# A change to a kernel

A Trainium2 kernel in raw Bass. Each change is traced through the code before it is run; then its result is given, and at the end why.

## The inputs

From the reference program:

~~~python
kernel_name = 'mk_lm_tower_d1_tok_ids512_r4_5c5a82'
~~~

The reference program's inputs, by name, type and shape:

~~~text
x: int32 [16, 512]
L0_tok_W: float32 [128, 50257]
L0_attn_W1: float32 [128, 10]
L0_attn_W2: float32 [10, 128]
L0_ffn_router_w1: float32 [128, 128]
L0_ffn_router_b1: float32 [128]
L0_ffn_router_w2: float32 [8, 128]
L0_ffn_router_b2: float32 [8]
L0_ffn_norm_s_w: float32 [128]
L0_ffn_norm_s_b: float32 [128]
L0_ffn_norm_t_w: float32 [128]
L0_ffn_norm_t_b: float32 [128]
L0_ffn_sp_in_w: float32 [4, 384, 128]
L0_ffn_sp_in_b: float32 [4, 384]
L0_ffn_sp_out_w: float32 [4, 128, 128]
L0_ffn_sp_out_b: float32 [4, 128]
L0_ffn_tq_w: float32 [4, 128, 128]
L0_ffn_tq_b: float32 [4, 128]
L0_ffn_tk_w: float32 [4, 128, 128]
L0_ffn_tk_b: float32 [4, 128]
L0_ffn_tv_w: float32 [4, 128, 128]
L0_ffn_tv_b: float32 [4, 128]
L0_ffn_tp_w: float32 [4, 128, 128]
L0_ffn_tp_b: float32 [4, 128]
L0_ffn_cross_in_w: float32 [384, 128]
L0_ffn_cross_in_b: float32 [384]
L0_ffn_cross_out_w: float32 [128, 128]
L0_ffn_cross_out_b: float32 [128]
L0_ffn_norm_mlp_w: float32 [128]
L0_ffn_norm_mlp_b: float32 [128]
L0_ffn_mlp_w1: float32 [512, 128]
L0_ffn_mlp_b1: float32 [512]
L0_ffn_mlp_w2: float32 [128, 512]
L0_ffn_mlp_b2: float32 [128]
~~~

## The kernel

This version passes the check below. Parts that the changes do not touch are left out, as marked.

~~~python
from contextlib import ExitStack
import concourse.bass as bass
from concourse import mybir
ALU = mybir.AluOpType
ACT = mybir.ActivationFunctionType
AX_X = mybir.AxisListType.X
F32 = mybir.dt.float32
BF16 = mybir.dt.bfloat16
I32 = mybir.dt.int32
U32 = mybir.dt.uint32
P = 128
B, T = 16, 512
NB = T // P
H, HD = 8, 16
K = 4
F = 4 * P
NPART = 3
# ... lines 18 to 23 stand in the diff
EPS = 1e-5
SCALE = HD ** -0.5
SCALE_D = 512.0 ** -0.5
# ... lines 27 to 51 stand in the diff
    return not isinstance(b, int) or 0 <= b < B
def desk_count(i):
    n = 3
    for j in range(i):
        n += sum(exists(j + DESK_BATCH[u]) for s in DESK for u in s)
    return n
DESK_FIRST = desk_count(STEADY[0])
DESK_USES = sum(len(s) for s in DESK)
def desk_use(name, b):
    if name[0] in "qkv" and name[1] == "S" and isinstance(b, int) and b == 0:
        return "qkv".index(name[0])
    i = b - DESK_BATCH[name]
    order = [u for s in DESK for u in s]
    at = order.index(name)
    if isinstance(i, int):
        return desk_count(i) + sum(exists(i + DESK_BATCH[u]) for u in order[:at])
    return DESK_FIRST + DESK_USES * (i - STEADY[0]) + at
def unit_no(kind, b):
    if kind == "C":
        return 3 * B - 1 if isinstance(b, int) and b == B - 1 else 3 * b + 4
    if isinstance(b, int) and b == 0:
        return "ST".index(kind)
    return 3 * b - 1 + "ST".index(kind)
def ring_place(kind, b, n, ring):
    steady = {"S": -1, "T": 0, "C": 4}
    u = unit_no(kind, b) if isinstance(b, int) else steady[kind] % 3
    assert 3 * TILES % ring == 0
    return (TILES * u + n) % ring
def at_least(eng, sem, value):
    if not isinstance(value, int) or value > 0:
        eng.wait_ge(sem, value)
def program(nc, x_ids, table, w12, router_w1, router_b1, router_w2, router_b2, norms, s_in, s_out, t_in, t_out,
            c_in, c_out, c_bias, mlp_w1, mlp_b1, mlp_w2, mlp_b2, out):
    out_v = out.rearrange("b (n p) d -> b p n d", p=P)
    with ExitStack() as ctx:
        ident = ctx.enter_context(nc.sbuf_tensor("ident", [P, P], F32))
        low = ctx.enter_context(nc.sbuf_tensor("low", [P, 1], F32))
        high = ctx.enter_context(nc.sbuf_tensor("high", [P, 1], F32))
        eps_t = ctx.enter_context(nc.sbuf_tensor("eps_t", [P, NB], F32))
        minus_half = ctx.enter_context(nc.sbuf_tensor("minus_half", [P, NB], F32))
        norm_cols = ctx.enter_context(nc.sbuf_tensor("norm_cols", [P, 6], F32))
        expert = ctx.enter_context(nc.sbuf_tensor("expert", [1, 2 * B], I32))
        X = ctx.enter_context(nc.sbuf_tensor("X", [P, B * NB, P + 2], F32))
        xhatT = ctx.enter_context(nc.sbuf_tensor("xhatT", [P, B, T], F32))
        psum = ctx.enter_context(nc.psum_tensor("psum", [P, 8, 512], F32))
        scrap = ctx.enter_context(nc.sbuf_tensor("scrap", [1, 1], F32))
        shared = (scrap, ident, low, high, eps_t, minus_half, norm_cols, expert, X, xhatT, psum)
# ... lines 99 to 111 left out
def pair_of(b, odd):
    return b // 2 if isinstance(b, int) else (b - odd) // 2
# ... lines 114 to 117 left out
def embed_and_mix(nc, shared, x_ids, table, w12, router_w1, router_b1, router_w2, router_b2, norms, out_v):
    scrap, ident, low, high, eps_t, minus_half, norm_cols, expert, X, xhatT, psum = shared
    with ExitStack() as ctx:
        def sb(name, shape, dt=F32):
            return ctx.enter_context(nc.sbuf_tensor(name, shape, dt))
        def sem(name):
            return ctx.enter_context(nc.semaphore(name))
# ... lines 125 to 147 left out
        parts = sb("parts", [64, NPART, B, T], BF16)
        qsd = sb("qsd", [P, B, T], BF16)
        ksd = sb("ksd", [P, B, T], BF16)
        mx = sb("mx", [P, B * NB])
        ng = sb("ng", [B * NB // 2, 2, P])
        ng_r = sb("ng_r", [B * NB // 2, 2, P])
        ng_p = sb("ng_p", [B * NB // 2, 2, NPART, P], BF16)
# ... lines 155 to 178 left out
        reduced = sem("reduced")
        max_turned = sem("max_turned")
        neg_step = sem("neg_step")
        rows_in = [sem("rows_in0"), sem("rows_in1")]
# ... lines 183 to 203 left out
        with nc.Block() as block:
            @block.sync
            def _(sp):
# ... lines 207 to 213 left out
                def stack(pair):
                    at_least(sp, stacked, 16 * 2 * NPROD * pair)
                    sp.wait_ge(lr_lo, 2 * pair + 2)
                    both = bass.ds(2 * pair, 2)
                    for g in range(NPROD):
                        sp.dma_start(qsd[HD * g:HD * g + HD, both, :], parts[0:HD, Q_PARTS[g], both, :])\
                            .then_inc(stacked, 16)
                        sp.dma_start(ksd[HD * g:HD * g + HD, both, :], parts[32:32 + HD, K_PARTS[g], both, :])\
                            .then_inc(stacked, 16)
# ... lines 223 to 225 left out
                for half in range(2):
                    sp.wait_ge(neg_step, 5 * half + 5)
                    for k in range(NPART):
                        sp.dma_start(qsd[RA + k:RA + k + 1, B // 2 * half:B // 2 * half + B // 2, :]
                                     .rearrange("o b (n t) -> o (b n) t", t=P), ng_p[:, half, k, :])\
                            .then_inc(rows_in[half], 16)
# ... lines 232 to 240 left out
            def _(pool):
# ... lines 242 to 268 left out
                def root(stats, var, done, number, mv, vare, rstd, used=None):
# ... lines 270 to 275 left out
                    nc.gpsimd.tensor_tensor(rstd, vare[:], minus_half[:], ALU.pow).then_inc(done, 1)
# ... lines 277 to 283 left out
            def _(dve):
# ... lines 285 to 293 left out
                def normalise(to, source, mv, rstd, done):
# ... lines 295 to 297 left out
                    last.then_inc(done, 1)
# ... lines 299 to 305 left out
                def negate(half):
                    dve.wait_ge(max_turned, half + 1)
                    nc.vector.tensor_scalar(ng[:, half, :], psum[0:B * NB // 2, MAXIMA, 0:P], -1.0, None, ALU.mult)\
                        .then_inc(neg_step, 1)
                    dve.wait_ge(neg_step, 5 * half + 1)
                    nc.vector.tensor_copy(ng_p[:, half, 0, :], ng[:, half, :]).then_inc(neg_step, 1)
                    dve.wait_ge(neg_step, 5 * half + 2)
                    nc.vector.tensor_tensor(ng_r[:, half, :], ng[:, half, :], ng_p[:, half, 0, :], ALU.subtract)\
                        .then_inc(neg_step, 1)
                    dve.wait_ge(neg_step, 5 * half + 3)
                    nc.vector.tensor_copy(ng_p[:, half, 1, :], ng_r[:, half, :]).then_inc(neg_step, 1)
                    dve.wait_ge(neg_step, 5 * half + 4)
                    nc.vector.tensor_tensor(ng_p[:, half, 2, :], ng_r[:, half, :], ng_p[:, half, 1, :], ALU.subtract)\
                        .then_inc(neg_step, 1)
                def first_norm(b, odd):
# ... lines 321 to 326 left out
                    if exists(b - MAX_LAG):
                        for k in range(2):
                            dve.wait_ge(scored, 2 * (b - MAX_LAG) + k + 1)
                            nc.vector.tensor_reduce(mx[:, bass.ds(NB * (b - MAX_LAG) + 2 * k, 2)],
                                                    psum[:, 2 * k:2 * k + 2, :], AX_X, ALU.max).then_inc(reduced, 1)
# ... lines 332 to 339 left out
                    if exists(b - 1):
                        dve.wait_ge(lr_hi, b)
                        nc.vector.tensor_tensor(rem[:, bass.ds(b - 1, 1), :].rearrange("p o t -> p (o t)"),
                                                psum[0:64, LR, :],
                                                parts[:, 0, bass.ds(b - 1, 1), :].rearrange("p o t -> p (o t)"),
                                                ALU.subtract).then_inc(lr_rem, 1)
                halves_of_pairs(dve, first_norm, (MAX_LAG + 1) // 2, B // 2, (B + MAX_LAG + 1) // 2)
                negate(1)
                def second_norms(b, odd):
# ... lines 349 to 362 left out
                    if exists(b - 2):
                        dve.wait_ge(rstd3, b - 1)
                        at_least(dve, xh_ready, b - 2)
                        nc.vector.scalar_tensor_tensor(out=shift3[:], in0=mv3[:, :, 0], scalar=-1.0, in1=rstd3_t[:],
                                                       op0=ALU.mult, op1=ALU.mult).then_inc(shift_ready, 1)
# ... lines 368 to 383 left out
                nc.vector.tensor_reduce(rsc[:, 0:1], rl[:], AX_X, ALU.max).then_inc(r_dve, 1)
                dve.wait_ge(r_dve, 3)
                nc.vector.tensor_scalar(rsc[:, 1:2], rsc[:, 0:1], -1.0, None, ALU.mult).then_inc(r_dve, 1)
# ... lines 387 to 389 left out
                nc.vector.tensor_scalar(rl[:], rex[:], rsc[:, 3:4], None, ALU.mult).then_inc(r_dve, 1)
# ... lines 391 to 405 left out
            def _(act):
# ... lines 407 to 459 left out
            def _(pe):
                pe.wait_ge(consts, 2)
                pe.wait_ge(loaded, 16 * LOADS)
                def turn_maxima(half):
                    pe.wait_ge(reduced, B * half + B)
                    at_least(pe, neg_step, 5 * half)
                    nc.tensor.transpose(psum[0:B * NB // 2, MAXIMA, 0:P],
                                        mx[:, B * NB // 2 * half:B * NB // 2 * (half + 1)], ident[:])\
                        .then_inc(max_turned, 1)
                def factors(b, odd):
                    if isinstance(b, int) and b == HALF_AT:
                        turn_maxima(0)
                    if exists(b - SCORE_LAG):
                        c = b - SCORE_LAG
                        pe.wait_ge(stacked, 16 * 2 * NPROD * (pair_of(c, odd) + 1))
                        for n in range(NB):
                            if n % 2 == 0:
                                at_least(pe, reduced, 2 * c - 1 + n // 2)
                            last = nc.tensor.matmul(
                                psum[:, n, :], qsd[0:RA, bass.ds(c, 1), P * n:P * n + P].rearrange("p o t -> p (o t)"),
                                ksd[0:RA, bass.ds(c, 1), :].rearrange("p o t -> p (o t)"), start=True, stop=True)
                            if n % 2 == 1:
                                last.then_inc(scored, 1)
                    if exists(b):
                        pe.wait_ge(normed1, b + 1)
                        at_least(pe, xT_ready, b)
                        for n in range(NB):
                            last = nc.tensor.transpose(psum[:, TURN, P * n:P * n + P], xs[:, odd, n, :], ident[:])
# ... lines 488 to 493 left out
                turn_maxima(1)
# ... lines 495 to 512 left out
                def turn(b, odd):
# ... lines 514 to 520 left out
                    for n in range(NB):
                        last = nc.tensor.transpose(psum[:, TURN, P * n:P * n + P], xh[:, n, :], ident[:])
                    last.then_inc(turned2, 1)
                def mix_and_turn(b, odd):
                    if isinstance(b, int) and b == B // 2 - 3:
                        pe.wait_ge(rows_in[1], 16 * NPART)
# ... lines 527 to 532 left out
                pe.wait_ge(rows_in[0], 16 * NPART)
                pe.wait_ge(x_kept, B)
                pe.wait_ge(neg_step, 6)
# ... lines 536 to 542 left out
def attend(nc, shared, s_in, s_out, t_in, t_out, c_in, c_out, c_bias):
    scrap, ident, low, high, eps_t, minus_half, norm_cols, expert, X, xhatT, psum = shared
    with ExitStack() as ctx:
        def sb(name, shape, dt=F32):
            return ctx.enter_context(nc.sbuf_tensor(name, shape, dt))
        def sem(name):
            return ctx.enter_context(nc.semaphore(name))
        KINDS = "STC"
# ... lines 551 to 553 left out
        w_in = {k: sb(f"w_in_{k}", [P, IN_COLS]) for k in KINDS}
# ... lines 555 to 559 left out
        qs = {k: sb(f"qs_{k}", [P, H, T], BF16) for k in KINDS}
        ks = {k: sb(f"ks_{k}", [P, H, T], BF16) for k in KINDS}
        va = {k: sb(f"va_{k}", [P, NB, GQ, 4, 32]) for k in KINDS}
        mx = {k: sb(f"mx_{k}", [P, TILES]) for k in KINDS}
        xn = sb("xn", [P, T])
        xt = sb("xt", [P, T])
        scaled = sb("scaled", [P, T])
        xres = sb("xres", [P, T])
        t_outT = sb("t_outT", [P, T])
# ... lines 569 to 577 stand in the diff
        u_high = sb("u_high", [P, T])
        s_high = sb("s_high", [P, T])
        s_right = sb("s_right", [P, T])
        s_log = sb("s_log", [P, T])
        s_recip = sb("s_recip", [P, T])
        oT = sb("oT", [P, T])
# ... lines 584 to 589 left out
        s_outs_in, folded, fold_kept, fold_in = sem("s_outs_in"), sem("folded"), sem("fold_kept"), sem("fold_in")
        scaled_in = sem("scaled_in")
        affine_done = sem("affine_done")
        desk_full = sem("desk_full")
        desk_free = sem("desk_free")
        hi_done, rem_done, mid_done, lo_done = (sem(n) for n in ("hi_done", "rem_done", "mid_done", "lo_done"))
# ... lines 596 to 605 stand in the diff
        low_out = sem("low_out")
        high_out = sem("high_out")
        s_merged, u_merged = sem("s_merged"), sem("u_merged")
        swapped = sem("swapped")
        logged = sem("logged")
        recip = sem("recip2")
        o_ready = sem("o_ready")
        x_biased = sem("x_biased")
        LOGITS, SUMS, DESK_BANK = RL, RL + RC, RL + RC + 1
        desk = psum[:, DESK_BANK, :]
        sums = psum[:, SUMS, :]
        def affine_no(i, slot):
            if isinstance(i, int) and i == B:
                return 3 * (B - 1) + 2
            return 3 * i + 1 + slot if not isinstance(i, int) or i else 1 + slot
        def input_no(name, b):
            if name == "xres":
                return affine_no(b + 1, 0)
            if isinstance(b, int) and b == 0:
                return ("xn", "xt").index(name)
            return affine_no(b - 1, 1 + ("xn", "xt").index(name))
        def units(i, slot):
            return ((("T", i), ("S", i), ("C", i - 2), ("T", i - 1)),
                    (("C", i - 1), ("T", i), ("S", i), ("C", i - 2)),
                    (("S", i + 1), ("C", i - 1), ("T", i), ("S", i)))[slot]
        def before(kind, b):
            if kind == "T":
                return "S", b
            if kind == "C":
                return ("C", b - 1) if isinstance(b, int) and b == B - 1 else ("T", b + 1)
            if isinstance(b, int) and b < 2:
                return ("T", 0) if b else None
            return "C", b - 2
        def before_in_oT(kind, b):
            if kind == "C":
                return ("T", b + 1) if not isinstance(b, int) or b < B - 1 else ("C", b - 1)
            if isinstance(b, int) and b < 2:
# ... lines 643 to 646 left out
        def whole_loop(eng, slot_program):
            for i in range(STEADY[0]):
                for slot in range(3):
                    slot_program(i, slot)
            nc.disable_value_cache = True
            with eng.Fori(STEADY[0], STEADY[1]) as i:
                for slot in range(3):
                    slot_program(i, slot)
            nc.disable_value_cache = False
            for i in range(STEADY[1], LAST):
                for slot in range(3):
                    slot_program(i, slot)
        with nc.Block() as block:
            @block.sync
            def _(sp):
                def weights(kind, b, tile, packs, done, use):
                    if isinstance(b, int) and b >= B:
                        return
                    if not isinstance(b, int) or b >= 1:
                        sp.wait_ge(desk_free, desk_use(use, b - 1) + 1)
                    e = sp.value_load(expert[0:1, bass.ds(2 * b + "ST".index(kind), 1)], min_val=0, max_val=K - 1)
                    sp.dma_start(tile[:], packs[bass.ds(e, 1), :, :].rearrange("o p n -> p (o n)")).then_inc(done, 16)
                def fold(b):
                    if isinstance(b, int) and b >= B:
                        return
                    if not isinstance(b, int) or b >= 1:
# ... lines 673 to 709 stand in the diff
            def _(pool):
                def affine(to, b, norm, name):
                    number = input_no(name, b)
                    at_least(pool, affine_done, number)
                    w, s = (norm_cols[:, c:c + 1].broadcast_to([P, T]) for c in (2 * norm, 2 * norm + 1))
                    nc.gpsimd.tensor_tensor(scaled[:], xhatT[:, bass.ds(b, 1), :].rearrange("p o t -> p (o t)"), w,
# ... lines 716 to 725 stand in the diff
                            pk, pb = before(kind, b)
                            pool.wait_ge(stack_in[pk], 16 * 2 * NPROD * (pb + 1))
                        pool.sem_inc(split_seen, 1)
                        nc.gpsimd.tensor_copy(parts[c][:, 0, :], f32[c][:]).then_inc(hi_done, 1)
                        pool.wait_ge(hi_done, n + 1)
                        nc.gpsimd.tensor_tensor(rem[c][:], f32[c][:], parts[c][:, 0, :], ALU.subtract)\
                            .then_inc(rem_done, 1)
                        pool.wait_ge(rem_done, n + 1)
                        pool.sem_inc(split_seen, 1)
                        nc.gpsimd.tensor_copy(parts[c][:, 1, :], rem[c][:]).then_inc(mid_done, 1)
# ... lines 736 to 750 stand in the diff
                        affine(xres, i - 1, 1, "xres")
                    if slot == 1 and exists(i - 2):
                        xb = X[:, bass.ds(NB * (i - 2), NB), 0:P]
                        nc.gpsimd.tensor_tensor(xb, xb, ob[:].unsqueeze(1).broadcast_to([P, NB, P]), ALU.add)\
                            .then_inc(x_biased, 1)
                    if exists(bo):
                        u = unit_no(ko, bo)
                        pool.wait_ge(recip, u + 1)
                        pool.wait_ge(u_merged, u + 1)
                        if ko == "S":
                            if not isinstance(bo, int) or bo >= 1:
                                pool.wait_ge(desk_full, desk_use("qC", bo - 1) + 1)
                        elif before_in_oT(ko, bo):
                            pool.wait_ge(desk_full, desk_use("o" + before_in_oT(ko, bo)[0], before_in_oT(ko, bo)[1]) + 1)
                        nc.gpsimd.tensor_tensor((oT_S if ko == "S" else oT)[:], u_all[:], s_recip[:], ALU.mult)\
                            .then_inc(o_ready, 1)
                    if slot == 1 and exists(i + 1):
                        pool.wait_ge(desk_full, desk_use("vS", i) + 1)
                        affine(xn, i + 1, 0, "xn")
                    if slot == 2 and exists(i + 1):
                        pool.wait_ge(desk_full, desk_use("vT", i) + 1)
                        affine(xt, i + 1, 1, "xt")
                affine(xn, 0, 0, "xn")
                nc.gpsimd.memset(mask_row[:], 0.0)
                nc.gpsimd.memset(mask_col[:], 0.0)
# ... lines 776 to 782 stand in the diff
                nc.gpsimd.affine_select(out=mask_col[:], in_=mask_col[:], compare_op=ALU.is_ge, fill=NEG, base=0,
                                        pattern=[[1, P]], channel_multiplier=-1).then_inc(consts, 1)
                affine(xt, 0, 1, "xt")
                pool.wait_ge(w_fixed, 48)
                whole_loop(pool, slot_program)
            @block.vector
            def _(dve):
                nc.vector.memset(ks["S"][RA:P, :, :], 1.0)
                nc.vector.tensor_copy(ident_bf[:], ident[:])
                def reduce(kind, b, n):
# ... lines 793 to 815 stand in the diff
                    dve.wait_ge(desk_full, desk_use("v" + kind, b) + 1)
                    if not isinstance(b, int) or b >= 1:
                        dve.wait_ge(summed, 8 * (unit_no(kind, b - 1) + 1))
                    for g in range(GQ):
                        last = nc.vector.tensor_tensor(
                            va[kind][:, :, g, :, HD * g:HD * g + HD],
                            desk.rearrange("p (n g j d) -> p n g j d", n=NB, g=GQ, j=4)[:, :, g],
                            w_in[kind][:, W_BV + 64 * g:W_BV + 64 * g + 64].rearrange("p (j d) -> p j d", j=4)
                            .unsqueeze(1).broadcast_to([P, NB, 4, HD]), ALU.add)
                        if g == 0:
                            last.then_inc(v_ready[kind], 1)
                        else:
                            last.then_inc(desk_free, 1)
                def swap(kind, b):
                    u = unit_no(kind, b)
                    dve.wait_ge(s_merged, u + 1)
                    at_least(dve, logged, u)
                    settle(nc, scrap)
                    nc.vector.stream_shuffle(s_right[:], s_all[:], mask=list(range(HD, 32)) + list(range(HD)))\
                        .then_inc(swapped, 1)
                def slot_program(i, slot):
                    (kn, bn), (ka, ba), (kb, bb), (ko, bo) = units(i, slot)
# ... lines 838 to 845 stand in the diff
                            if n == SWAP_AT:
                                swap(ko, bo)
                            if n == KEEP_AT and ko == "T":
                                at = desk_use("oT", bo)
                                dve.wait_ge(desk_full, at + 1)
                                dve.wait_ge(affine_done, input_no("xres", bo) + 1)
                                if not isinstance(bo, int) or bo >= 1:
                                    dve.wait_ge(desk_full, desk_use("vC", bo - 1) + 1)
                                nc.vector.scalar_tensor_tensor(out=t_outT[:], in0=desk, scalar=w_out["T"][:, O_B:O_B + 1],
                                                               in1=xres[:], op0=ALU.add, op1=ALU.add)\
                                    .then_inc(desk_free, 1)
                            if n == KEEP_AT and ko == "C":
                                dve.wait_ge(desk_full, desk_use("oC", bo) + 1)
                                dve.wait_ge(x_biased, bo + 1)
                                xb = X[:, bass.ds(NB * bo, NB), 0:P]
                                nc.vector.tensor_tensor(xb, xb, desk.rearrange("p (n d) -> p n d", n=NB), ALU.add)\
                                    .then_inc(desk_free, 1)
                dve.wait_ge(ones_in, 1)
                values("S", 0)
                for k in KINDS:
                    if k != "S":
                        last = nc.vector.memset(ks[k][RA:P, :, :], 1.0)
# ... lines 868 to 876 left out
            def _(act):
                def project(kind, b, c):
                    if not exists(b):
                        return
                    n = 2 * unit_no(kind, b) + c
                    act.wait_ge(desk_full, desk_use("qk"[c] + kind, b) + 1)
                    at_least(act, rem_done, n - 1)
                    shift = w_fold[:, P:P + 1] if kind == "C" and c == 0 else w_in[kind][:, W_BQ + c:W_BQ + c + 1]
                    nc.scalar.activation(f32[c][:], desk, ACT.Identity, bias=shift)\
                        .then_inc(desk_free, 1)
                def exponential(kind, b, n):
                    u = unit_no(kind, b)
                    t0 = first_key(kind, n)
                    act.wait_ge(logits_in, TILES * u + n + 1)
                    if n % 4 == 0:
                        at_least(act, summed, 8 * u + n // 4 - 1)
                    nc.scalar.activation(probs[:, n // 4 % 2, n % 4, t0:T], psum[:, LOGITS + ring_place(kind, b, n, RC), t0:T], ACT.Exp,
                                         scale=SCALE).then_inc(exped, 1)
                def second_group(kind, b):
                    u = unit_no(kind, b)
# ... lines 897 to 900 left out
                def reciprocal(kind, b):
                    u = unit_no(kind, b)
# ... lines 903 to 907 left out
                def slot_program(i, slot):
                    (kn, bn), _, (kb, bb), (ko, bo) = units(i, slot)
                    for n in range(TILES):
                        if n == GROUP_2_AT and exists(bo):
                            second_group(ko, bo)
                        if n == RECIP_AT and exists(bo):
                            reciprocal(ko, bo)
                        for c in range(2):
                            if n == KEPT_AT[c]:
                                project(kn, bn, c)
                        if n == GROUP_1_AT and exists(bb):
                            u = unit_no(kb, bb)
# ... lines 920 to 924 left out
                        if n < LAG and exists(bo):
                            exponential(ko, bo, TILES - LAG + n)
                        if n >= LAG and exists(bb):
                            exponential(kb, bb, n - LAG)
# ... lines 929 to 931 left out
                project("S", 0, 0)
                project("S", 0, 1)
                whole_loop(act, slot_program)
            @block.tensor
            def _(pe):
                def project(kind, b, c, part):
                    if not exists(b):
                        return
                    source = {"S": xn, "T": xt, "C": t_outT if c else oT_S}[kind]
                    weight = w_fold if kind == "C" and c == 0 else w_in[kind]
                    use = desk_use("qkv"[c] + kind, b)
                    if part == 0:
                        at_least(pe, desk_free, use)
                        if kind == "C":
                            if c == 0:
                                pe.wait_ge(fold_in, 16 * b + 16)
                                pe.wait_ge(o_ready, unit_no("S", b) + 1)
                            else:
                                pe.wait_ge(desk_free, desk_use("oT", b) + 1)
                        elif c == 0:
                            pe.wait_ge(win_in[kind], 16 * b + 16)
                            pe.wait_ge(affine_done, input_no({"S": "xn", "T": "xt"}[kind], b) + 1)
                    width = T // PROJECT_PARTS[c]
                    at = slice(width * part, width * part + width)
                    if c < 2:
                        last = nc.tensor.matmul(desk[:, at], weight[:, P * c:P * c + P], source[:, at],
                                                start=True, stop=True)
                    else:
                        for n in range(width // P * part, width // P * (part + 1)):
                            last = nc.tensor.matmul(desk[:, P * n:P * n + P], source[:, P * n:P * n + P],
                                                    w_in[kind][:, W_V:W_V + P], start=True, stop=True)
                    if part == PROJECT_PARTS[c] - 1:
                        last.then_inc(desk_full, 1)
                def score(kind, b, n):
                    u = unit_no(kind, b)
                    if n == 0:
                        pe.wait_ge(stack_in[kind], 16 * 2 * NPROD * (b + 1))
                    at_least(pe, reduced, TILES * u + n - RL + 1)
                    hd, tb = n // NB, n % NB
                    keys = P * (tb + 1) if kind == "T" else T
                    last = nc.tensor.matmul(psum[:, ring_place(kind, b, n, RL), 0:keys], qs[kind][0:RA, hd, P * tb:P * tb + P],
                                            ks[kind][0:RA, hd, 0:keys], start=True, stop=True)
                    if kind == "T":
# ... lines 975 to 984 stand in the diff
                    last = nc.tensor.matmul(psum[:, bank, t0:T], ks[kind][0:RB, hd, P * s:P * s + P],
                                            qs[kind][0:RB, hd, t0:T], start=True, stop=True)
                    if kind == "T":
                        last = nc.tensor.matmul(psum[:, bank, t0:t0 + P], ident_bf[:], mask_col[:],
                                                start=False, stop=True, skip_group_check=True)
                    last.then_inc(logits_in, 1)
                def weigh(kind, b, q):
                    u = unit_no(kind, b)
                    g, s = q // NB, q % NB
                    pe.wait_ge(exped, TILES * u + 4 * q + 4)
                    if q == 0:
                        pe.wait_ge(v_ready[kind], b + 1)
                        pe.wait_ge(desk_free, desk_use("v" + kind, b) + 1)
# ... lines 998 to 1006 left out
                def output(kind, b, part):
                    u = unit_no(kind, b)
                    if part == 0:
                        pe.wait_ge(o_ready, u + 1)
                        pe.wait_ge(desk_free, desk_use("o" + kind, b))
# ... lines 1012 to 1014 left out
                    at = slice(width * part, width * part + width)
                    if kind == "C":
                        for n in range(width // P * part, width // P * (part + 1)):
                            last = nc.tensor.matmul(desk[:, P * n:P * n + P], oT[:, P * n:P * n + P],
                                                    w_out[kind][:, O_W:O_W + P], start=True, stop=True)
                    else:
                        last = nc.tensor.matmul(desk[:, at], w_out[kind][:, O_W:O_W + P], oT[:, at],
                                                start=True, stop=True)
                    if part == OUTPUT_PARTS - 1:
                        last.then_inc(desk_full, 1)
                def slot_program(i, slot):
                    (kn, bn), (ka, ba), (kb, bb), (ko, bo) = units(i, slot)
# ... lines 1027 to 1036 stand in the diff
                        if n < LAG and exists(bo):
                            logits(ko, bo, TILES - LAG + n)
                        if n >= LAG and exists(bb):
                            logits(kb, bb, n - LAG)
                        if n % 4 == WEIGH_AT:
                            q = (n - LAG) // 4 - 1
                            if q < 0 and exists(bo):
                                weigh(ko, bo, q + 8)
                            if q >= 0 and exists(bb):
                                weigh(kb, bb, q)
                        if 0 <= n - OUTPUT_AT < OUTPUT_PARTS and exists(bo) and ko != "S":
                            output(ko, bo, n - OUTPUT_AT)
                for c in range(3):
                    for part in range(PROJECT_PARTS[c]):
                        project("S", 0, c, part)
# ... lines 1052 to 1064 left out
def feed_forward(nc, shared, mlp_w1, mlp_b1, mlp_w2, mlp_b2, out_v):
    scrap, ident, low, high, eps_t, minus_half, norm_cols, expert, X, xhatT, psum = shared
    with ExitStack() as ctx:
        def sb(name, shape, dt=F32):
            return ctx.enter_context(nc.sbuf_tensor(name, shape, dt))
        def sem(name):
            return ctx.enter_context(nc.semaphore(name))
# ... lines 1072 to 1080 left out
        hT = sb("hT", [P, 2, T])
# ... lines 1082 to 1094 left out
        with nc.Block() as block:
            @block.sync
            def _(sp):
# ... lines 1098 to 1119 left out
            def _(pool):
                def sequence(b, odd):
# ... lines 1122 to 1126 left out
                    if exists(b - 4):
                        c = b - 4
                        if isinstance(c, int) and c == 0:
# ... lines 1130 to 1139 left out
            def _(dve):
# ... lines 1141 to 1163 left out
                def scale_shift(b, odd):
                    dve.wait_ge(turned, b + 1)
                    at_least(dve, up_done, F // P * (b - 1))
                    nc.vector.tensor_scalar(hT[:, odd, :], psum[:, TURN[odd], :], norm_cols[:, 4:5], norm_cols[:, 5:6],
                                            ALU.mult, ALU.add).then_inc(hT_ready, 1)
# ... lines 1169 to 1180 left out
            def _(act):
# ... lines 1182 to 1193 left out
            def _(pe):
# ... lines 1195 to 1223 left out
def kernel(**inputs):
# ... lines 1225 to 1228 left out
    rows = np.arange(P).reshape(GQ, 4, HD).transpose(1, 0, 2).reshape(P)
# ... lines 1230 to 1272 left out
~~~

## The check

Each version is built for the chip and then run in the instruction-level simulator with its race detector on. The run must end, and the outputs must be finite and agree with the reference within bounds. A version can fail by a data race, a semaphore race, a deadlock, NaN or inf, wrong values, a read of memory that it has not written, or a refusal by the build. The simulator fills memory that was never written with NaN and refuses most reads of bytes that still belong to an earlier tile.

## Change 1, to the kernel above

~~~diff
--- before.py
+++ after.py
@@ -18,6 +18,7 @@
 Q_PARTS = (0, 0, 0, 1, 1, 2)
 K_PARTS = (0, 1, 2, 0, 1, 0)
 NPROD = len(Q_PARTS)
+NEG_STEPS = 4
 RA = NPROD * HD
 RB = RA + NPART
 GQ = H // 4
@@ -27,25 +28,26 @@
 NEG = -1e30
 EXP_AND_LN = 6
 GELU_SET = 10
-TURN_AT, NEGATE_AT = 1, 1
-PROJECT_AT = (5, 8, 12)
-KEPT_AT = (6, 9)
+TURN_AT, KEEP_MAXIMA_AT = (19, 6), (18, 5)
+PROJECT_AT = (3, 9, 12)
+KEPT_AT = (4, 10)
 WEIGH_AT = 3
 VALUES_AT = 16
 GROUP_1_AT, GROUP_2_AT = 28, 12
-SWAP_AT, RECIP_AT = 17, 21
+SWAP_AT, RECIP_AT = 21, 23
 OUTPUT_AT, KEEP_AT = 29, 31
 PROJECT_PARTS, OUTPUT_PARTS = (1, 1, 4), 2
 LAG = 8
 TILES = H * NB
+HALF = TILES // 2
 RL, RC = 3, 3
 W_Q, W_K, W_V, W_BQ, W_BK, W_BV = 0, P, 2 * P, 3 * P, 3 * P + 1, 3 * P + 2
 IN_COLS = W_BV + P
 O_W, O_B = 0, P
 OUT_COLS = P + 1
-DESK = (("mC", "qT", "kT", "vT", "oT"), ("mS", "qC", "kC", "vC", "oC"), ("mT", "qS", "kS", "vS"))
-DESK_BATCH = {"mC": -2, "qT": 0, "kT": 0, "vT": 0, "oT": -1, "mS": 0, "qC": -1, "kC": -1, "vC": -1, "oC": -2,
-              "mT": 0, "qS": 1, "kS": 1, "vS": 1}
+DESK = (("qT", "mC", "kT", "vT", "hS", "oT"), ("qC", "mS", "kC", "vC", "hT", "oC"), ("qS", "mT", "kS", "vS", "hC"))
+DESK_BATCH = {"qT": 0, "mC": -2, "kT": 0, "vT": 0, "hS": 0, "oT": -1, "qC": -1, "mS": 0, "kC": -1, "vC": -1, "hT": 0,
+              "oC": -2, "qS": 1, "mT": 0, "kS": 1, "vS": 1, "hC": -1}
 STEADY = (2, B - 1)
 LAST = B + 2
 def exists(b):
@@ -569,9 +571,9 @@
         f32 = [sb(f"f32_{c}", [P, T]) for c in "qk"]
         rem = [sb(f"rem_{c}", [P, T]) for c in "qk"]
         parts = [sb(f"parts_{c}", [P, NPART, T], BF16) for c in "qk"]
-        ng = sb("ng2", [TILES, P])
-        ng_r = sb("ng2_r", [TILES, P])
-        ng_p = sb("ng2_p", [TILES, NPART, P], BF16)
+        ng = sb("ng2", [HALF, 2, P])
+        ng_r = sb("ng2_r", [HALF, 2, P])
+        ng_p = sb("ng2_p", [HALF, 2, NPART, P], BF16)
         probs = sb("probs2", [P, 2, 4, T])
         u_all = sb("u_all", [P, T])
         s_all = sb("s_all", [P, T])
@@ -596,10 +598,11 @@
         split_seen = sem("split_seen")
         v_ready = {k: sem(f"v_ready_{k}") for k in KINDS}
         stack_in = {k: sem(f"stack_in_{k}") for k in KINDS}
-        rows_in = {k: sem(f"rows_in_{k}") for k in KINDS}
+        rows_in = [{k: sem(f"rows_in_{k}_{half}") for k in KINDS} for half in range(2)]
         scored = sem("scored2")
         reduced = sem("reduced2")
-        neg_step = sem("neg_step2")
+        maxima_kept, neg_step = [sem("maxima_kept0"), sem("maxima_kept1")], [sem("neg_step0"), sem("neg_step1")]
+        maxima_seen = sem("maxima_seen")
         logits_in = sem("logits_in2")
         exped = sem("exped2")
         summed = sem("summed2")
@@ -673,37 +676,44 @@
                         sp.wait_ge(desk_free, desk_use("qC", b - 1) + 1)
                     e = sp.value_load(expert[0:1, bass.ds(2 * b, 1)], min_val=0, max_val=K - 1)
                     sp.dma_start(w_fold[:], folds[:, bass.ds(e, 1), :].rearrange("p o n -> p (o n)")).then_inc(fold_in, 16)
-                def stack(kind, b):
+                def stack(kind, b, c):
                     if exists(b):
-                        if not isinstance(b, int) or b >= 1:
+                        if c == 0 and (not isinstance(b, int) or b >= 1):
                             sp.wait_ge(logits_in, TILES * (unit_no(kind, b - 1) + 1))
-                        for c, (tile, order) in enumerate(((qs[kind], Q_PARTS), (ks[kind], K_PARTS))):
-                            for part, done in enumerate((hi_done, mid_done, lo_done)):
-                                sp.wait_ge(done, 2 * unit_no(kind, b) + c + 1)
-                                for g in range(NPROD):
-                                    if order[g] == part:
-                                        sp.dma_start(tile[HD * g:HD * g + HD, :, :],
-                                                     parts[c][:, part, :]).then_inc(stack_in[kind], 16)
+                        tile, order = ((qs[kind], Q_PARTS), (ks[kind], K_PARTS))[c]
+                        for part, done in enumerate((hi_done, mid_done, lo_done)):
+                            sp.wait_ge(done, 2 * unit_no(kind, b) + c + 1)
+                            for g in range(NPROD):
+                                if order[g] == part:
+                                    sp.dma_start(tile[HD * g:HD * g + HD, :, :],
+                                                 parts[c][:, part, :]).then_inc(stack_in[kind], 16)
+                def rows(kind, b, half):
+                    if not exists(b):
+                        return
+                    sp.wait_ge(neg_step[half], NEG_STEPS * (unit_no(kind, b) + 1))
+                    heads = slice(H // 2 * half, H // 2 * half + H // 2)
+                    for k in range(NPART):
+                        sp.dma_start(qs[kind][RA + k:RA + k + 1, heads, :].rearrange("o h (n t) -> o (h n) t", t=P),
+                                     ng_p[:, half, k, :]).then_inc(rows_in[half][kind], 16)
                 def slot_program(i, slot):
-                    (kn, bn), _, (kb, bb), _ = units(i, slot)
-                    if exists(bb):
-                        sp.wait_ge(neg_step, 5 * (unit_no(kb, bb) + 1))
-                        for k in range(NPART):
-                            sp.dma_start(qs[kb][RA + k:RA + k + 1, :, :].rearrange("o h (n t) -> o (h n) t", t=P),
-                                         ng_p[:, k, :]).then_inc(rows_in[kb], 16)
+                    (kn, bn), (ka, ba), (kb, bb), _ = units(i, slot)
                     if slot == 0:
                         weights("S", i + 1, w_in["S"], s_in, win_in["S"], "vS")
                     if slot == 1:
                         weights("T", i + 1, w_in["T"], t_in, win_in["T"], "vT")
                         weights("T", i, w_out["T"], t_out, wout_in, "oT")
                         fold(i)
-                    stack(kn, bn)
+                    stack(kn, bn, 0)
+                    rows(kb, bb, 1)
+                    stack(kn, bn, 1)
+                    rows(ka, ba, 0)
                 weights("S", 0, w_in["S"], s_in, win_in["S"], "vS")
                 weights("T", 0, w_in["T"], t_in, win_in["T"], "vT")
                 for tile, source in ((w_in["C"], c_in), (w_out["C"], c_out), (ob, c_bias)):
                     sp.dma_start(tile[:], source).then_inc(w_fixed, 16)
                 sp.dma_start(s_outs[:], s_out.rearrange("k p n -> p k n")).then_inc(s_outs_in, 16)
-                stack("S", 0)
+                stack("S", 0, 0)
+                stack("S", 0, 1)
                 sp.wait_ge(fold_kept, 2)
                 whole_loop(sp, slot_program)
             @block.gpsimd
@@ -716,10 +726,10 @@
                                             ALU.mult).then_inc(scaled_in, 1)
                     pool.wait_ge(scaled_in, number + 1)
                     nc.gpsimd.tensor_tensor(to[:], scaled[:], s, ALU.add).then_inc(affine_done, 1)
-                def split(kind, b):
+                def split(kind, b, *which):
                     if not exists(b):
                         return
-                    for c in range(2):
+                    for c in which:
                         n = 2 * unit_no(kind, b) + c
                         pool.wait_ge(desk_free, desk_use("qk"[c] + kind, b) + 1)
                         if before(kind, b):
@@ -736,15 +746,38 @@
                         pool.wait_ge(mid_done, n + 1)
                         nc.gpsimd.tensor_tensor(parts[c][:, 2, :], rem[c][:], parts[c][:, 1, :], ALU.subtract)\
                             .then_inc(lo_done, 1)
+                def split_maxima(kind, b, half):
+                    if not exists(b):
+                        return
+                    u = unit_no(kind, b)
+                    done, at = neg_step[half], NEG_STEPS * u
+                    pool.wait_ge(maxima_kept[half], u + 1)
+                    if before(kind, b):
+                        pk, pb = before(kind, b)
+                        pool.wait_ge(rows_in[half][pk], 16 * NPART * (pb + 1))
+                    pool.sem_inc(maxima_seen, 1)
+                    nc.gpsimd.tensor_copy(ng_p[:, half, 0, :], ng[:, half, :]).then_inc(done, 1)
+                    pool.wait_ge(done, at + 1)
+                    nc.gpsimd.tensor_tensor(ng_r[:, half, :], ng[:, half, :], ng_p[:, half, 0, :], ALU.subtract)\
+                        .then_inc(done, 1)
+                    pool.wait_ge(done, at + 2)
+                    pool.sem_inc(maxima_seen, 1)
+                    nc.gpsimd.tensor_copy(ng_p[:, half, 1, :], ng_r[:, half, :]).then_inc(done, 1)
+                    pool.wait_ge(done, at + 3)
+                    nc.gpsimd.tensor_tensor(ng_p[:, half, 2, :], ng_r[:, half, :], ng_p[:, half, 1, :], ALU.subtract)\
+                        .then_inc(done, 1)
                 def slot_program(i, slot):
-                    (kn, bn), _, _, (ko, bo) = units(i, slot)
-                    split(kn, bn)
+                    (kn, bn), (ka, ba), (kb, bb), (ko, bo) = units(i, slot)
+                    split(kn, bn, 0)
+                    split_maxima(kb, bb, 1)
+                    split(kn, bn, 1)
                     if exists(bo):
                         u = unit_no(ko, bo)
                         pool.wait_ge(high_out, u + 1)
                         pool.wait_ge(low_out, u + 1)
                         nc.gpsimd.tensor_tensor(s_all[:], s_all[:], s_high[:], ALU.add).then_inc(s_merged, 1)
                         nc.gpsimd.tensor_tensor(u_all[:], u_all[:], u_high[:], ALU.add).then_inc(u_merged, 1)
+                    split_maxima(ka, ba, 0)
                     if slot == 0 and exists(i - 1):
                         if not isinstance(i, int) or i >= 2:
                             pool.wait_ge(desk_free, desk_use("oT", i - 2) + 1)
@@ -776,7 +809,7 @@
                 for k in KINDS:
                     last = nc.gpsimd.memset(va[k][:], 1.0)
                 last.then_inc(ones_in, 1)
-                split("S", 0)
+                split("S", 0, 0, 1)
                 pool.wait_ge(ones_in, 1)
                 nc.gpsimd.affine_select(out=mask_row[:], in_=mask_row[:], compare_op=ALU.is_ge, fill=NEG, base=0,
                                         pattern=[[-1, P]], channel_multiplier=1).then_inc(consts, 1)
@@ -793,23 +826,17 @@
                     u = unit_no(kind, b)
                     dve.wait_ge(scored, TILES * u + n + 1)
                     last_key = P * (n % NB + 1) if kind == "T" else T
-                    nc.vector.tensor_reduce(mx[kind][:, n:n + 1], psum[:, ring_place(kind, b, n, RL), 0:last_key], AX_X, ALU.max)\
-                        .then_inc(reduced, 1)
-                def negate(kind, b):
+                    nc.vector.tensor_reduce(mx[kind][:, n:n + 1], psum[:, ring_place(kind, b, n, RL), 0:last_key], AX_X, ALU.max,
+                                            negate=True).then_inc(reduced, 1)
+                def keep_maxima(kind, b, half):
+                    if not exists(b):
+                        return
                     u = unit_no(kind, b)
-                    dve.wait_ge(desk_full, desk_use("m" + kind, b) + 1)
-                    nc.vector.tensor_scalar(ng[:], desk[0:TILES, 0:P], -1.0, None, ALU.mult).then_inc(desk_free, 1)
-                    dve.wait_ge(desk_free, desk_use("m" + kind, b) + 1)
-                    if before(kind, b):
-                        pk, pb = before(kind, b)
-                        dve.wait_ge(rows_in[pk], 16 * NPART * (pb + 1))
-                    nc.vector.tensor_copy(ng_p[:, 0, :], ng[:]).then_inc(neg_step, 1)
-                    dve.wait_ge(neg_step, 5 * u + 1)
-                    nc.vector.tensor_tensor(ng_r[:], ng[:], ng_p[:, 0, :], ALU.subtract).then_inc(neg_step, 1)
-                    dve.wait_ge(neg_step, 5 * u + 2)
-                    nc.vector.tensor_copy(ng_p[:, 1, :], ng_r[:]).then_inc(neg_step, 1)
-                    dve.wait_ge(neg_step, 5 * u + 3)
-                    nc.vector.tensor_tensor(ng_p[:, 2, :], ng_r[:], ng_p[:, 1, :], ALU.subtract).then_inc(neg_step, 2)
+                    use = desk_use("hm"[half] + kind, b)
+                    dve.wait_ge(desk_full, use + 1)
+                    at_least(dve, neg_step[half], NEG_STEPS * u)
+                    nc.vector.tensor_copy(ng[:, half, :], desk[0:HALF, 0:P]).then_inc(maxima_kept[half], 1)
+                    dve.sem_inc(desk_free, 1)
                 def values(kind, b):
                     if not exists(b):
                         return
@@ -838,8 +865,10 @@
                     for n in range(TILES):
                         if exists(ba):
                             reduce(ka, ba, n)
-                        if n == NEGATE_AT and exists(bb):
-                            negate(kb, bb)
+                        if n == KEEP_MAXIMA_AT[0]:
+                            keep_maxima(ka, ba, 0)
+                        if n == KEEP_MAXIMA_AT[1]:
+                            keep_maxima(kb, bb, 1)
                         if n == VALUES_AT:
                             values(kn, bn)
                         if exists(bo):
@@ -975,10 +1004,17 @@
                         last = nc.tensor.matmul(psum[:, ring_place(kind, b, n, RL), P * tb:keys], ident_bf[:], mask_row[:],
                                                 start=False, stop=True, skip_group_check=True)
                     last.then_inc(scored, 1)
+                def turn_maxima(kind, b, half):
+                    if not exists(b):
+                        return
+                    pe.wait_ge(reduced, TILES * unit_no(kind, b) + HALF * (half + 1))
+                    at_least(pe, desk_free, desk_use("hm"[half] + kind, b))
+                    nc.tensor.transpose(desk[0:HALF, 0:P], mx[kind][:, HALF * half:HALF * half + HALF], ident[:])\
+                        .then_inc(desk_full, 1)
                 def logits(kind, b, n):
                     u = unit_no(kind, b)
-                    if n == 0:
-                        pe.wait_ge(rows_in[kind], 16 * NPART * (b + 1))
+                    if n % HALF == 0:
+                        pe.wait_ge(rows_in[n // HALF][kind], 16 * NPART * (b + 1))
                     at_least(pe, exped, TILES * u + n - RC + 1)
                     hd, s, t0 = n // 16 * 4 + n % 4, n // 4 % NB, first_key(kind, n)
                     bank = LOGITS + ring_place(kind, b, n, RC)
@@ -1027,10 +1063,10 @@
                     for n in range(TILES):
                         if exists(ba):
                             score(ka, ba, n)
-                        if n == TURN_AT and exists(bb):
-                            pe.wait_ge(reduced, TILES * (unit_no(kb, bb) + 1))
-                            at_least(pe, desk_free, desk_use("m" + kb, bb))
-                            nc.tensor.transpose(desk[0:TILES, 0:P], mx[kb][:], ident[:]).then_inc(desk_full, 1)
+                        if n == TURN_AT[0]:
+                            turn_maxima(ka, ba, 0)
+                        if n == TURN_AT[1]:
+                            turn_maxima(kb, bb, 1)
                         for c in range(3):
                             if 0 <= n - PROJECT_AT[c] < PROJECT_PARTS[c]:
                                 project(kn, bn, c, n - PROJECT_AT[c])
~~~

### Trace

1. The diff in order.
 - Constants: `NEG_STEPS = 4`; new turn, keep, project, swap and reciprocal positions; `HALF = 16`; `DESK` gains `hS`, `hT`, `hC`, with `m*` between q and k.
 - `ng`, `ng_r`, `ng_p` become `[16, 2, ...]`.
 - Semaphores: `rows_in`, `maxima_kept`, `neg_step` per half; `maxima_seen`.
 - sync: `stack` is split by c; `rows` per half.
 - gpsimd: `split(..., *which)`; new `split_maxima`.
 - vector: `reduce` with `negate=True`; `negate` becomes `keep_maxima`, which ends in a standalone `dve.sem_inc(desk_free, 1)`.
 - tensor: `turn_maxima` per half; `logits` waits on rows every 16 tiles.

2. Desk order against PE order. Slot 0 on PE: q at 3, `mC` at 6, k at 9, v at 12-15, `hS` at 19, `oT` at 29-30. That is the tuple `("qT","mC","kT","vT","hS","oT")`. Slot 1 matches with `oC`, slot 2 without an output. The first three uses are `S` batch 0; `desk_count(0)` is 3, so i=0 gives `qT`=3, `kT`=4, `vT`=5, `hS`=6. In slot 1, `qC`, `kC`, `vC`, `oC` are absent: `mS`=7, `hT`=8. Slot 2: `qS`(1)=9, `mT`(0)=10, `kS`(1)=11, `vS`(1)=12. In the steady range 2..14 every batch exists. The numbering closes.

3. Can the new positions deadlock? DVE takes half 0 at n=18 after reduction 18; PE needs `reduced >= 32u+16` and does the turn after score 19, which needs `reduced >= 32u+17`. Both are already met. Half 1: keep at n=5, turn at n=6 after score 6, which needs `32u+4`. PE's k at 9 needs the keep at 5; ACT empties q at 4 and k at 10. Pool order `split(.,0)`, `split_maxima(kb,1)`, `split(.,1)` follows those positions, and the merge that `swap` at 21 needs comes before `split_maxima(ka,0)`. SP follows the same order. No cycle shows.

4. Halves and heads. `mx` column n is head n//4, token block n%4, so columns 0-15 are heads 0-3. `logits` uses `hd = n//16*4 + n%4`: n=0..15 touch heads 0-3, n=16..31 heads 4-7. `rows` writes heads `4*half` to `4*half+3`. The wait at `n % HALF == 0` uses `rows_in[n // HALF]`. Values agree, and negation moves into the reduction before the transpose, so the sign is kept once.

5. Reuse of the small buffers. `ng[:, half]` is rewritten after `neg_step[half] >= 4u`, which is after all four gpsimd steps of the previous unit. `ng_p` waits on `rows_in[half][pk]` for the preceding unit, 48 per batch. Each gpsimd step waits for the one whose result it reads. GpSimd touches only SBUF. Row DMAs write `qs` rows RA..RA+2 while scores read `0:RA`; `stack(.,0)` earlier waited for the previous batch's logits. These close.

6. What frees the desk after a maxima copy? The lines are
 `nc.vector.tensor_copy(ng[:, half, :], desk[0:HALF, 0:P]).then_inc(maxima_kept[half], 1)`
 `dve.sem_inc(desk_free, 1)`.
 The removed `negate` attached `desk_free` to the instruction that read the desk. Here the increment is a separate instruction with no wait on `maxima_kept`. The Trainium skill's page on PSUM says that an increment on a sequencer instruction follows dispatch of earlier work, not its completion. So `desk_free` may rise while the copy still reads. Does something else hold PE until the copy ends?

7. Half 0, next desk writer `oT` or `oC`: `output` waits on `o_ready`, and gpsimd produces that after `split_maxima(ka, ba, 0)`, which waited on `maxima_kept[0]`. Ordered. Where no output follows (`hT` at i=0), PE's scores 20..31 wait up to `reduced >= 32u+29`; those reductions follow the copy on the vector queue, which the skill's engine pages give as strict FIFO. Ordered by that. After `hC`, the next slot's scores or the full-count wait of `turn_maxima` do the same.

8. Half 1, next writer k at n=9. Score 9 waits `reduced >= 32u + 9 - 3 + 1 = 32u+7`, so reduction 6 has finished; DVE issues the copy after reduction 5 and before reduction 6. In a middle trip (i=5, slot 2: `ka` = C4, `kb` = T5, `kn` = S6) the overwrite is therefore held, through an unrelated semaphore and with no trip to spare.

9. Does that hold wherever a k follows an m? It needs `ka` to exist. Slot 0 pairs `T i` with `S i`, so it does. Slot 1 at i=16 has `kn` = C15 but `ka` = T16 and `kb` = S16 absent, so there is no `mS`. Last trips i=16, 17 in slot 0: after `mC` comes only `oT`(15) or later `oC`(15), held through gpsimd's `split_maxima(kb,bb,1)` and `o_ready`. Slot 2 at i=0: `units(0,2)` = S1, C-1, T0, S0. `exists(-1)` is false, so there are no scores and no reductions, yet `mT`(0) and `kS`(1) both run.

10. That trip by hand. PE at n=6: transpose into `desk[0:16, 0:128]`, `desk_full` to 11. DVE: `wait_ge(desk_full, 11)`, the copy is dispatched, then `sem_inc` takes `desk_free` to 11. PE after that: `logits(S,0,30)`, `logits(S,0,31)`, `weigh(S,0,6)`, and at n=8 `logits(T,0,0)`, waiting on `rows_in[0]["T"]` (half 0, kept a slot earlier) and `exped`. At n=9, `project("S",1,1,0)` waits only `desk_free >= 11`; the `kind == "C"` and `c == 0` arms do not apply. ACT's exponentials wait on logits and sums, not on `maxima_kept[1]`. So the matmul writing `desk[:, 0:512]` has no chain from the copy's completion: TensorE write against VectorE read, same bank, partitions 0-15.

11. Semaphore side: each desk use waits for all earlier frees, and DVE increments only after `desk_full` reached its own use, so `desk_free` counts stay in order. A semaphore race is not seen. Whether the builder accepts `negate=True` cannot be told from the printed lines; the form looks ordinary.

12. Weighing. Numbering, counts, halves and buffer reuse hold. The one open place is the detached `desk_free` increment, covered by chance of other waits except in slot 2 of i=0, where `kS`(1) may overwrite the bank that the copy of `mT`(0) reads. The forecast is a data race on the desk bank; the doubt is whether the detector takes an in-order `sem_inc` as following the copy.

Verdict before the run: it fails with a data race (chance of passing: 30 in 100).

### Result

The version failed with a data race.

~~~text
PsumBankConflict: PSUM bank conflict (core 0): PE WRITE(psum) and the earlier DVE READ(psum) both use PSUM bank 7, partitions 0-31, and nothing orders them: the earlier instruction is DVE instruction #871 and engine PE is only synchronized with DVE instructions through #870.
Prior Instruction I-4649 : DVE TensorCopy wait:S[neg_step1]>=4 out=[dt.float32@ng2_set+128:[[256, 16], [1, 128]]] in=[dt.float32@psum_set+3584:[[4096, 16], [1, 128]]]  update:S[maxima_kept1]++1
Current Instruction I-9050 :  PE Matmult wait:S[desk_free]>=11 out=[dt.float32@psum_set+3584:[[4096, 128], [1, 512]]] in=[dt.float32@xn_set:[[512, 128], [1, 512]], dt.float32@w_in_S_set+128:[[514, 128], [1, 128]]] start_tensor_calc=True stop_tensor_calc=True tile_size=(128, 128) tile_position=(0, 0)  update:S[desk_full]++1
~~~

## Trying a fix

Steps 6 and 10 found this fault: `TensorCopy` #871 is the half 1 copy of `mT`(0), the `Matmult` with `desk_free` >= 11 is `kS`(1), and PE knows DVE only through #870. The copy itself must raise `desk_free`; gpsimd can wait on that same count, as `split` does, so `maxima_kept` goes.

~~~diff
--- before.py
+++ after.py
@@ -602,5 +602,5 @@
         scored = sem("scored2")
         reduced = sem("reduced2")
-        maxima_kept, neg_step = [sem("maxima_kept0"), sem("maxima_kept1")], [sem("neg_step0"), sem("neg_step1")]
+        neg_step = [sem("neg_step0"), sem("neg_step1")]
         maxima_seen = sem("maxima_seen")
         logits_in = sem("logits_in2")
@@ -752,5 +752,5 @@
                     u = unit_no(kind, b)
                     done, at = neg_step[half], NEG_STEPS * u
-                    pool.wait_ge(maxima_kept[half], u + 1)
+                    pool.wait_ge(desk_free, desk_use("hm"[half] + kind, b) + 1)
                     if before(kind, b):
                         pk, pb = before(kind, b)
@@ -836,6 +836,5 @@
                     dve.wait_ge(desk_full, use + 1)
                     at_least(dve, neg_step[half], NEG_STEPS * u)
-                    nc.vector.tensor_copy(ng[:, half, :], desk[0:HALF, 0:P]).then_inc(maxima_kept[half], 1)
-                    dve.sem_inc(desk_free, 1)
+                    nc.vector.tensor_copy(ng[:, half, :], desk[0:HALF, 0:P]).then_inc(desk_free, 1)
                 def values(kind, b):
                     if not exists(b):
~~~

`desk_free` now rises when the copy completes, so PE's next desk write follows the read, and gpsimd's wait for `desk_use` + 1 covers `ng`. Later increments follow PE's wait for the earlier ones, so they are ordered after the counted ones and no semaphore race arises. The numbering and the number of increments stay the same. The risk is a second fault that this one hid, in lines left out or later in the run. Chance of passing: 80 in 100.

The patched version passed the check.

The run confirms that the build and the whole check accept the patched version; it was not run on a chip. The patch cures the reported fault of half 1 and orders half 0 in the same way, because the copy itself now raises `desk_free`. That the copy itself must do so is too strict: a vector wait on `maxima_kept` between the copy and the `sem_inc` would also order the increment after the read. It gives up only the separate count `maxima_kept`: gpsimd waits on the shared desk count, whose earlier increments already came before the copy. The other printed `sem_inc` calls, on `split_seen` and `maxima_seen`, have no printed waiter.

## Why change 1 failed

The deciding rule is in the Trainium skill's page on PSUM: an increment on a sequencer instruction is by itself no completion signal. So it belongs on the instruction that uses the bank or on a later compute instruction of the same engine, unless a wait for that instruction's completion or an explicit drain stands before it. Before the change `negate` kept to that, with `.then_inc(desk_free, 1)` on the instruction that read the desk. On a chip the page lets the increment fire during the copy, and TensorE against VectorE in one bank and quadrant raises PSUM_COLLISION with wrong data.

The trace in hindsight. The forecast was right. Step 10 decided it, and step 6 gave the cause.

Steps 7 and 8 stand as far as the run goes. The VectorE page's warning that program order is no data-visibility fence concerns a later op that reads what an earlier op wrote, not the end of an earlier op's read. Before the reported matmul PE had already issued the transpose for `mS`(0) over the bank that the copy of `hS`(0) reads, waiting on reductions later than that copy, and the detector reported nothing there.

Step 9's "there is no `mS`" holds, since S of batch 16 does not exist.

The doubt in step 12, whether the detector takes an in-order `sem_inc` as following the copy, is settled: it does not. With the increment on the copy, the patched version passed.

To carry over. When a change moves a buffer-free increment off the instruction that reads the buffer onto a standalone `sem_inc`, check each next writer, first and last trips included, for another wait that covers the read's completion.
